# A change to a kernel

A Trainium2 kernel in raw Bass. Each change is traced through the code before it is run; then its result is given, and at the end why.

## The inputs

From the reference program:

~~~python
kernel_name = 'mk_gnn_resnorm_d4_gnn_r8_548fa7'
~~~

The reference program's inputs, by name, type and shape:

~~~text
x: float32 [6250, 128]
src: int32 [106250]
dst: int32 [106250]
edge_type_4: int32 [106250]
L0_gnn_W_proj: float32 [128, 128]
L0_gnn_a_src: float32 [1, 4, 32]
L0_gnn_a_tgt: float32 [1, 4, 32]
L0_gnn_bias: float32 [128]
L1_gnn_W_msg: float32 [128, 128]
L1_gnn_W_self: float32 [128, 128]
L1_gnn_b_self: float32 [128]
L1_gnn_gamma: float32 [128]
L1_gnn_beta: float32 [128]
L2_gnn_w_i: float32 [128]
L2_gnn_w_j: float32 [128]
L3_gnn_weight: float32 [5, 128, 128]
L3_gnn_bias: float32 [5, 128]
~~~

## The kernel

This version passes the check below. Parts that the changes do not touch are left out, as marked.

~~~python
import numpy as np
from contextlib import ExitStack
import concourse.bass as bass
from concourse import mybir
FP = mybir.dt.float32
BF = mybir.dt.bfloat16
I32 = mybir.dt.int32
ALU = mybir.AluOpType
ACT = mybir.ActivationFunctionType
AXX = mybir.AxisListType.X
RMAX = bass.bass_isa.ReduceOp.max
ds = bass.ds
P = 128
N = 6250
E = 106250
D = 128
# ... lines 17 to 20 left out
NB = -(-N // P)
NP = NB * P
LAST = N - (NB - 1) * P
U = 8
RING = 4
K = -(-E // (P * U * RING)) * U * RING
GROUPS = K // U
LAPS = K // (U * RING)
FIRST = 3
CHUNKS = LAPS - FIRST
LEFT = CHUNKS * 2
AHEAD = U * RING
TG = -(-K // P)
KP = TG * P
W = 96
GP = P // U
WIDE = NP + W
# ... lines 38 to 61 left out
class Chain:
    def __init__(self, eng, sem, start=0):
        self.eng, self.sem, self.start, self.n = eng, sem, start, 0
    def step(self, ins):
        self.n += 1
        ins.then_inc(self.sem, 1)
        self.eng.wait_ge(self.sem, self.start + self.n)
# ... lines 69 to 71 left out
        self.turned = sem(f"{name}_n_turned")
        self.taken = sem(f"{name}_n_taken")
        self.x_in, self.x_used = sem(f"{name}_n_xin"), sem(f"{name}_n_xused")
        self.chain, self.part_chain = sem(f"{name}_n_chain"), sem(f"{name}_n_pchain")
        self.root_in, self.root_out = sem(f"{name}_n_rin"), sem(f"{name}_n_rout")
        self.inverted, self.scaled = sem(f"{name}_n_inv"), sem(f"{name}_n_scaled")
        self.rows_ready, self.stored = sem(f"{name}_n_rows"), sem(f"{name}_n_stored")
        self.rows_turned, self.copied = sem(f"{name}_n_rturned"), sem(f"{name}_n_copied")
        self.multiplied, self.kept = sem(f"{name}_n_mult"), sem(f"{name}_n_kept")
        self.self_out = sem(f"{name}_n_sout")
        self.parts, self.parts_out = sem(f"{name}_n_parts"), sem(f"{name}_n_pout")
def per(ap, n):
    return ap.unsqueeze(len(ap.shape)).to_broadcast([*ap.shape, n])
def times(ap, n):
    return ap.unsqueeze(1).to_broadcast([ap.shape[0], n, *ap.shape[1:]])
def build(nc, x, xT, src, dst, etype, w_proj, a_src, a_tgt, bias0, w_msgT, w_selfT, b_self,
# ... lines 88 to 90 left out
    with ctx:
        def sb(name, shape, dt=FP):
            return ctx.enter_context(nc.sbuf_tensor(name, shape, dt))
        def sem(name):
            return nc.alloc_semaphore(name=name)
# ... lines 96 to 105 left out
        MASKD = dram("run_mask", (KP * P,), BF)
# ... lines 107 to 113 left out
        T3 = dram("table3", (R * NP, D))
        SPILL = dram("rows_ahead", (GROUPS, P, U * (D + 2)))
        IDX3D = dram("index3", (P, KP), I32)
        RUNS = dram("running_max", ((K + U) * P, D))
# ... lines 118 to 120 left out
        X = XBUF[:, 0:NP].rearrange("p (b f) -> p b f", f=D)
        BIG = sb("BIG", [P, H * WIDE])
        ACC = BIG[:, 0:WIDE]
        HS = BIG[:, WIDE:WIDE + NP].rearrange("p (b f) -> p b f", f=D)
        XB = BIG[:, 2 * WIDE:2 * WIDE + NP].rearrange("p (b f) -> p b f", f=D)
        AGG = XB
# ... lines 127 to 138 left out
        at = 2 * LW
# ... lines 140 to 150 left out
        IDX3 = BIG[:, 4 * WIDE - KP:4 * WIDE].bitcast(I32)
        LO = BIG[:, 3 * WIDE + 9 * P:3 * WIDE + 9 * P + KP]
        RELROW = sb("RELROW", [P, KP])
# ... lines 154 to 168 left out
        BASE = sb("BASE", [1, TG * GP], I32)
# ... lines 170 to 176 left out
        IOTA = sb("IOTA", [P, P])
        IDENT = sb("IDENT", [P, P])
# ... lines 179 to 182 left out
        EPS = sb("EPS", [P, 1])
# ... lines 184 to 188 left out
        HAS = sb("HAS", [P, NB])
        ENDF = sb("ENDF", [P, NB])
        ENDI = sb("ENDI", [P, NB], I32)
# ... lines 192 to 195 left out
        G = sb("G", [P, RING, U, D + H])
        IC = sb("IC", [P, RING * U], I32)
        SEL = sb("SEL", [P, 2, U, W])
# ... lines 199 to 204 left out
        GW = sb("GW", [P, 2, U, D])
# ... lines 206 to 216 left out
        PS = [ctx.enter_context(nc.psum_tensor(f"PS{i}", [P, 512], FP)) for i in range(8)]
# ... lines 218 to 225 left out
        def pass_wait(eng):
            eng.sem_inc(passed, 1)
# ... lines 228 to 247 left out
            order = sb("order", [TG, GP])
# ... lines 249 to 405 left out
        def table0():
# ... lines 407 to 423 left out
            ROWI, STARTI, NEXTI = (BIG[:, at + 16 + i * LB3:at + 16 + (i + 1) * LB3].bitcast(I32) for i in range(3))
# ... lines 425 to 549 left out
        def first_indices(rows, ready):
            a.copy(IC[:], rows[:, 0:AHEAD]).then_inc(ready, RING)
# ... lines 552 to 555 left out
        def gather_group(pool, table, width, b, gathered):
            for u in range(U):
                pool.indirect_dma_start(
                    out=G[:, b, u, 0:width], out_offset=None, in_=table,
                    in_offset=bass.IndirectOffsetOnAxis(
                        ap=IC[:, b * U + u:b * U + u + 1], axis=0)).then_inc(gathered[b], 16)
# ... lines 562 to 588 left out
        def window(eng, reg):
            return eng.snap(reg, min_val=0, max_val=NP)
        def add_window(dve, w, q, sum_chain, before, den_chain=None):
# ... lines 592 to 602 left out
        def load_turn(sp, reg, pss, turn, table, n, placed_rows, terms, row_in, win_in, slots=range(RING)):
# ... lines 604 to 672 left out
        def not_counted(eng):
            return eng.value_load(FLAG[0:1, 8:9], min_val=0, max_val=1) > 0
        def is_counted(eng):
            return eng.value_load(FLAG[0:1, 8:9], min_val=0, max_val=1) < 1
# ... lines 677 to 707 left out
        def turn_rows(pe, S, n, nb, kept=False):
# ... lines 709 to 887 left out
        def edges0():
# ... lines 889 to 983 left out
            STEPS = 7
# ... lines 985 to 1075 left out
                def _(pool):
                    gather_rows(pool, T0, D + H, ic_ready, opened, gathered, rows_used, 0)
# ... lines 1078 to 1240 left out
                def _(sp):
                    with sp.If(out_of_order(sp, 5)):
                        with sp.Fori(0, CHUNKS) as n:
                            load_x(sp, S, n, n * 2)
                        sp.wait_ge(S.x_in, 16 * CHUNKS)
                    sp.nop()
# ... lines 1247 to 1267 left out
                def _(pool):
                    with pool.If(out_of_order(pool, 5)):
                        pool.wait_ge(red_in, 1)
                        g.partition_all_reduce(SC[:, 1:2], SC[:, 0:1], P, RMAX).then_inc(red_out, 1)
                    pool.nop()
# ... lines 1273 to 1305 left out
                def _(sp):
                    whole = NB - 1 - LEFT
                    sp.dma_start(XIN[0:LAST, whole * P:(whole + 1) * P], x[(NB - 1) * P:N]).then_inc(tail, 16)
                    sp.dma_start(rows(XIN, whole),
                                 x[LEFT * P:(NB - 1) * P].rearrange("(b p) f -> p b f", p=P)).then_inc(S.x_in, 16)
                    sp.wait_ge(tail, 16)
# ... lines 1312 to 1421 left out
                def _(pool):
                    with pool.If(not_counted(pool)):
                        gather_rows(pool, T1, D, ic_ready, opened, gathered, pe_done, 2)
                    pool.nop()
# ... lines 1426 to 1543 left out
            def step(l):
                return begins.get(l), begins.get(l - 1), begins.get(l - 2)
# ... lines 1546 to 1788 left out
                def _(pe):
                    start_pe(pe, S)
                    messages(pe, S, 0, nb)
                    turn_rows(pe, S, 0, nb)
                    scores(pe, S, 0, nb)
                @block.gpsimd
                def _(pool):
                    pool.wait_ge(red_in, 1)
                    g.partition_all_reduce(SC[:, 8:10], SC[:, 0:2], P, RMAX).then_inc(red_out, 1)
# ... lines 1798 to 1849 left out
                def _(act):
                    with act.If(act.value_load(FLAG[0:1, 2:3], min_val=0, max_val=1) > 0):
                        with act.Fori(0, K) as tile:
                            act.wait_ge(read, tile + 1)
                            a.copy(IC[:, 0:1], SRC[:, ds(tile, 1)]).then_inc(ic_ready, 1)
                    act.nop()
# ... lines 1856 to 2056 left out
        def edges2v_wide():
# ... lines 2058 to 2064 left out
            STEPS = 6
# ... lines 2066 to 2093 left out
                def _(pool):
                    with pool.If(pool.value_load(FLAG[0:1, 3:4], min_val=0, max_val=1) > 0):
                        gather_rows(pool, V2, 2, ic_ready, opened, gathered, rows_used, 0)
# ... lines 2097 to 2160 left out
        def edges2v_near():
# ... lines 2162 to 2169 left out
            L, STEPS = U * P, 8
            PLACE = GF[:, 0:2 * L].rearrange("p (q u n) -> p q u n", q=2, u=U)
# ... lines 2172 to 2341 left out
        def edges2():
# ... lines 2343 to 2347 left out
            STEPS = 2
            with nc.Block() as block:
                @block.sync
                def _(sp):
                    with sp.If(is_general(sp)):
                        load_weights3(sp, w_in)
                        sp.wait_ge(w_in, 48)
                    sp.nop()
# ... lines 2356 to 2367 left out
                def _(pool):
                    with pool.If(is_general(pool)):
                        gather_rows(pool, T2, D, ic_ready, opened, gathered, pe_done, 2)
                    pool.nop()
# ... lines 2372 to 2426 left out
        def layer2():
# ... lines 2428 to 2440 left out
            L, STEPS, TURNS, PAIRS = U * P, 8, 2, GROUPS // 2
            ESTEPS = 5
            PLACE = BIG[:, WIDE:WIDE + 2 * L].rearrange("p (q u n) -> p q u n", q=2, u=U)
# ... lines 2444 to 2463 left out
            PICKED = 56
# ... lines 2465 to 2529 left out
            with nc.Block() as block:
                @block.sync
                def _(sp):
                    with sp.If(is_streamed(sp)):
# ... lines 2534 to 2539 left out
                        sp.dma_start(LOB[:, 0, :], LOD[0:L].unsqueeze(0).to_broadcast([P, L])).then_inc(lo_in[0], 16)
# ... lines 2541 to 2554 left out
                        sp.wait_ge(S.stored, 32 * CHUNKS + 32)
                    sp.nop()
                def act_sums(act, first, end, fetch0):
                    with act.Fori(first, end) as lap:
                        for h in range(2):
                            turn = lap * 2 + h
                            for b in range(RING):
# ... lines 2562 to 2570 left out
                                for u in range(U):
                                    ins = a.activation(PLACE[:, q, u, :],
                                                       PS[3 + 2 * q + u // 4][:, (u % 4) * P:(u % 4 + 1) * P],
                                                       ACT.Copy, scale=WE[:, q, u, 0:1])
                                ins.then_inc(place_copied, 1)
# ... lines 2576 to 2611 left out
                def gather_turns(pool, first, end, table, width):
                    with pool.Fori(first, end) as turn:
                        for b in range(RING):
                            pool.wait_ge(ic_ready, edge(turn, b) + 1)
                            pool.wait_ge(kept_rows[b], turn * 16 + 16)
                            pass_wait(pool)
                            for u in range(U):
                                pool.indirect_dma_start(
                                    out=GS[:, b, u, 0:width], out_offset=None, in_=table,
                                    in_offset=bass.IndirectOffsetOnAxis(
                                        ap=IC[:, b * U + u:b * U + u + 1], axis=0)).then_inc(gathered[b], 16)
                @block.gpsimd
                def _(pool):
                    with pool.If(is_streamed(pool)):
                        gather_turns(pool, 0, PICKED // RING, T2, D)
                        gather_turns(pool, PICKED // RING, LAPS, T2C, C)
                    pool.nop()
# ... lines 2629 to 2638 left out
                def pe_group(pe, turn, b):
# ... lines 2640 to 2644 left out
                    pe.wait_ge(sel_ready, i + 1)
                    pe.wait_ge(landed[b], turn * 16 + 16)
                    pe.wait_ge(added, i + 1)
# ... lines 2648 to 2710 left out
                def place_hot(dve, count, q):
                    dve.wait_ge(lo_in[q], count)
                    v.tensor_scalar(LOT[:, q, :], LOB[:, q, :], PART[:, 0:1], None, ALU.is_equal).then_inc(lo_hot, 1)
                def dve_group(dve, regs, turn, b):
                    i, q = edge(turn, b), b % 2
                    k, k8 = i * U, (i + 1) * U
                    picked = i < PICKED
# ... lines 2718 to 2734 left out
                    v.tensor_tensor(SEL[:, q], SEL[:, q], per(WEP[:, q], W), ALU.mult).then_inc(sel_ready, 1)
# ... lines 2736 to 2738 left out
                    dve.sem_inc(added, 1)
# ... lines 2740 to 2753 left out
                def _(dve):
                    regs = [dve.alloc_register(f"y_base{q}") for q in range(2)]
                    with dve.If(is_streamed(dve)):
                        ce = Chain(dve, zeroed)
                        v.memset(ACC[:], 0.0).then_inc(acc_chain, 1)
# ... lines 2759 to 2774 left out
                        dve.sem_inc(added, 1)
# ... lines 2776 to 2826 left out
        def again2():
            S = Node(sem, "a2")
            with nc.Block() as block:
                @block.sync
                def _(sp):
                    with sp.If(is_general(sp)):
# ... lines 2833 to 2835 left out
                        sp.wait_ge(S.stored, 32 * CHUNKS + 32)
                    sp.nop()
                @block.scalar
                def _(act):
                    with act.If(is_general(act)):
                        start_acts(act, S)
                        with act.Fori(0, CHUNKS) as n:
                            copy_sums(act, S, n, n * 2, 2, False)
                            root(act, S, n + 1, 2)
                            write_rows(act, S, n, n * 2, 2, X, False)
# ... lines 2846 to 2848 left out
                def _(pe):
                    with pe.If(is_general(pe)):
                        start_pe(pe, S)
                        with pe.Fori(0, CHUNKS) as n:
# ... lines 2853 to 2857 left out
                def _(dve):
                    with dve.If(is_general(dve)):
                        start_dve(dve, S)
                        dve.sem_inc(S.kept, 1)
                        with dve.Fori(0, CHUNKS) as n:
# ... lines 2863 to 2866 left out
        def rest2():
            S = Node(sem, "r2")
            idx_in = sem("r2_idx")
            nb = NB - LEFT
            with nc.Block() as block:
                @block.sync
                def _(sp):
                    sp.dma_start(IDX3, IDX3D).then_inc(idx_in, 16)
                    sp.sem_inc(S.stored, 32)
                    store_rows3(sp, S, 0, LEFT, nb)
                    sp.wait_ge(S.stored, 32 + 16 * nb)
                    sp.wait_ge(idx_in, 16)
                @block.scalar
                def _(act):
                    start_acts(act, S)
                    copy_sums(act, S, 0, LEFT, nb, False)
                    root(act, S, 1, nb)
                    write_rows(act, S, 0, LEFT, nb, X, False)
                    copy_turned(act, S, 0, nb)
                @block.tensor
                def _(pe):
                    start_pe(pe, S)
                    turn_sums(pe, S, 0, nb, False)
                    turn_rows(pe, S, 0, nb)
                    relations(pe, S, 0, nb)
                @block.vector
                def _(dve):
                    start_dve(dve, S)
                    dve.sem_inc(S.kept, 1)
                    mix_weighted(dve, S, 0, LEFT, nb)
                    scales(dve, S, 1, 0, nb)
                    keep_relations(dve, S, 0, LEFT, nb)
        def edges3():
            ic_ready, turned, scanned = sem("e3_ic"), sem("e3_turned"), sem("e3_scanned")
            back, copied, zeroed = sem("e3_back"), sem("e3_copied"), sem("e3_zeroed")
            gathered = [sem(f"e3_gathered{b}") for b in range(RING)]
            mask_in, stored = [sem("e3_mask0"), sem("e3_mask1")], [sem("e3_stored0"), sem("e3_stored1")]
            chain = sem("e3_chain")
            L = U * P
            MB = BIG[:, 3 * WIDE:3 * WIDE + L].bitcast(BF).rearrange("p (q e) -> p q e", q=2)
            RM = GW[:].rearrange("p q u f -> p q (u f)")
            RB = BIG[:, 3 * WIDE + L:3 * WIDE + 3 * L].rearrange("p (q u f) -> p q u f", q=2, u=U)
            groups_out = RUNS.rearrange("(i u p) f -> p i u f", u=U, p=P)
# ... lines 2910 to 2956 stand in the diff
                                           RM[:, q, u * P:(u + 1) * P], IDENT[:])
# ... lines 2958 to 2999 stand in the diff
            got = [sem(f"f_got{c}") for c in range(-(-NB // 4))]
            chain, root_in, root_out, scaled = sem("f_chain"), sem("f_rin"), sem("f_rout"), sem("f_scaled")
            inverted, written, stored = sem("f_inverted"), sem("f_written"), sem("f_stored")
            MO = GF[:, 0:NB * 8].rearrange("p (b f) -> p b f", f=8)
            B6 = GF[:, NB * 8:NB * 14].rearrange("p (b f) -> p b f", f=6)
            parts = [(c, c * 4, min(NB, c * 4 + 4)) for c in range(len(got))]
# ... lines 3006 to 3015 stand in the diff
                    dve.wait_ge(inverted, c + 1)
                    v.scalar_tensor_tensor(MO[:, b0:b1, 3], MO[:, b0:b1, 4], -1.0, MO[:, b0:b1, 2], ALU.mult,
# ... lines 3018 to 3073 stand in the diff
            nc.all_engine_barrier()
def kernel(x, src, dst, edge_type_4, L0_gnn_W_proj, L0_gnn_a_src, L0_gnn_a_tgt, L0_gnn_bias, L1_gnn_W_msg,
           L1_gnn_W_self, L1_gnn_b_self, L1_gnn_gamma, L1_gnn_beta, L2_gnn_w_i, L2_gnn_w_j, L3_gnn_weight,
           L3_gnn_bias):
    import concourse.bacc as bacc
    from concourse.bass_utils import run_bass_kernel_spmd
    x = np.asarray(x)
    row = lambda y: np.asarray(y).reshape(1, -1)
    arrays = {
        "x": x, "xT": x.T, "src": src, "dst": dst, "etype": edge_type_4, "w_proj": L0_gnn_W_proj,
        "a_src": row(L0_gnn_a_src), "a_tgt": row(L0_gnn_a_tgt), "bias0": row(L0_gnn_bias),
        "w_msgT": np.asarray(L1_gnn_W_msg).T, "w_selfT": np.asarray(L1_gnn_W_self).T, "b_self": row(L1_gnn_b_self),
        "gamma": row(L1_gnn_gamma), "beta": row(L1_gnn_beta), "w_i": row(L2_gnn_w_i).T, "w_j": row(L2_gnn_w_j).T,
# ... lines 3087 to 3092 left out
    args["out"] = nc.dram_tensor("out", (N, D), FP, kind="ExternalOutput").ap()
    build(nc, **args)
    return run_bass_kernel_spmd(nc, [arrays], core_ids=[0]).results[0]["out"]
~~~

## The check

Each version is built for the chip and then run in the instruction-level simulator with its race detector on. The run must end, and the outputs must be finite and agree with the reference within bounds. A version can fail by a data race, a semaphore race, a deadlock, NaN or inf, wrong values, a read of memory that it has not written, or a refusal by the build. The simulator fills memory that was never written with NaN and refuses most reads of bytes that still belong to an earlier tile.

## Change 1, to the kernel above

~~~diff
--- before.py
+++ after.py
@@ -2910,47 +2910,53 @@
             with nc.Block() as block:
                 @block.scalar
                 def _(act):
-                    first_indices(IDX3, ic_ready)
-                    act.sem_inc(copied, 2)
-                    with act.Fori(0, LAPS) as turn:
-                        for b in range(RING):
-                            i, q = turn * RING + b, 1 - b % 2
-                            k = act.snap(turn * AHEAD + (b * U + AHEAD), min_val=AHEAD, max_val=K + AHEAD - U)
-                            act.wait_ge(turned, i + 1)
-                            a.copy(IC[:, b * U:(b + 1) * U], IDX3[:, ds(k, U)]).then_inc(ic_ready, 1)
-                            act.wait_ge(back, i + 2)
-                            act.wait_ge(stored[q], (turn * 2 + b // 2) * 16 + 16)
-                            a.copy(RB[:, q, 0:4, :], PS[4 + 2 * q][:].rearrange("p (u f) -> p u f", u=4))
-                            a.copy(RB[:, q, 4:8, :], PS[5 + 2 * q][:].rearrange("p (u f) -> p u f", u=4)).then_inc(copied, 1)
-                    act.wait_ge(back, GROUPS + 2)
-                    act.wait_ge(stored[1], (LAPS * 2) * 16 + 16)
-                    a.copy(RB[:, 1, 0:4, :], PS[6][:].rearrange("p (u f) -> p u f", u=4))
-                    a.copy(RB[:, 1, 4:8, :], PS[7][:].rearrange("p (u f) -> p u f", u=4)).then_inc(copied, 1)
+                    with act.If(not_counted(act)):
+                        first_indices(IDX3, ic_ready)
+                        act.sem_inc(copied, 2)
+                        with act.Fori(0, LAPS) as turn:
+                            for b in range(RING):
+                                i, q = turn * RING + b, 1 - b % 2
+                                k = act.snap(turn * AHEAD + (b * U + AHEAD), min_val=AHEAD, max_val=K + AHEAD - U)
+                                act.wait_ge(turned, i + 1)
+                                a.copy(IC[:, b * U:(b + 1) * U], IDX3[:, ds(k, U)]).then_inc(ic_ready, 1)
+                                act.wait_ge(back, i + 2)
+                                act.wait_ge(stored[q], (turn * 2 + b // 2) * 16 + 16)
+                                a.copy(RB[:, q, 0:4, :], PS[4 + 2 * q][:].rearrange("p (u f) -> p u f", u=4))
+                                a.copy(RB[:, q, 4:8, :], PS[5 + 2 * q][:].rearrange("p (u f) -> p u f", u=4)).then_inc(copied, 1)
+                        act.wait_ge(back, GROUPS + 2)
+                        act.wait_ge(stored[1], (LAPS * 2) * 16 + 16)
+                        a.copy(RB[:, 1, 0:4, :], PS[6][:].rearrange("p (u f) -> p u f", u=4))
+                        a.copy(RB[:, 1, 4:8, :], PS[7][:].rearrange("p (u f) -> p u f", u=4)).then_inc(copied, 1)
+                    act.nop()
                 @block.gpsimd
                 def _(pool):
-                    with pool.Fori(0, LAPS) as turn:
-                        for b in range(RING):
-                            pool.wait_ge(ic_ready, turn * RING + b + 1)
-                            pass_wait(pool)
-                            gather_group(pool, T3, D, b, gathered)
+                    with pool.If(not_counted(pool)):
+                        with pool.Fori(0, LAPS) as turn:
+                            for b in range(RING):
+                                pool.wait_ge(ic_ready, turn * RING + b + 1)
+                                pass_wait(pool)
+                                gather_group(pool, T3, D, b, gathered)
+                    pool.nop()
                 @block.sync
                 def _(sp):
-                    sp.sem_inc(stored[0], 16)
-                    sp.sem_inc(stored[1], 16)
-                    sp.wait_ge(zeroed, 1)
-                    with sp.Fori(0, LAPS) as turn:
-                        for b in range(RING):
-                            i, q = turn * RING + b, 1 - b % 2
-                            sp.wait_ge(scanned, i + 1)
-                            sp.dma_start(MB[:, b % 2, :], MASKD[ds(turn * (RING * L) + b * L, L)].unsqueeze(0)
-                                         .to_broadcast([P, L])).then_inc(mask_in[b % 2], 16)
-                            sp.wait_ge(copied, i + 3)
-                            sp.dma_start(groups_out[:, ds(i, 1), :, :].rearrange("p i u f -> p (i u) f"),
-                                         RB[:, q]).then_inc(stored[q], 16)
-                    sp.wait_ge(copied, GROUPS + 3)
-                    sp.dma_start(groups_out[:, GROUPS, :, :], RB[:, 1]).then_inc(stored[1], 16)
-                    sp.wait_ge(stored[0], LAPS * 2 * 16 + 16)
-                    sp.wait_ge(stored[1], LAPS * 2 * 16 + 32)
+                    with sp.If(not_counted(sp)):
+                        sp.sem_inc(stored[0], 16)
+                        sp.sem_inc(stored[1], 16)
+                        sp.wait_ge(zeroed, 1)
+                        with sp.Fori(0, LAPS) as turn:
+                            for b in range(RING):
+                                i, q = turn * RING + b, 1 - b % 2
+                                sp.wait_ge(scanned, i + 1)
+                                sp.dma_start(MB[:, b % 2, :], MASKD[ds(turn * (RING * L) + b * L, L)].unsqueeze(0)
+                                             .to_broadcast([P, L])).then_inc(mask_in[b % 2], 16)
+                                sp.wait_ge(copied, i + 3)
+                                sp.dma_start(groups_out[:, ds(i, 1), :, :].rearrange("p i u f -> p (i u) f"),
+                                             RB[:, q]).then_inc(stored[q], 16)
+                        sp.wait_ge(copied, GROUPS + 3)
+                        sp.dma_start(groups_out[:, GROUPS, :, :], RB[:, 1]).then_inc(stored[1], 16)
+                        sp.wait_ge(stored[0], LAPS * 2 * 16 + 16)
+                        sp.wait_ge(stored[1], LAPS * 2 * 16 + 32)
+                    sp.nop()
                 def turn_back(pe, q):
                     for u in range(U):
                         last = t.transpose(PS[4 + 2 * q + u // 4][:, (u % 4) * P:(u % 4 + 1) * P],
@@ -2958,42 +2964,46 @@
                     last.then_inc(back, 1)
                 @block.tensor
                 def _(pe):
-                    pe.sem_inc(back, 1)
-                    with pe.Fori(0, LAPS) as turn:
-                        for b in range(RING):
-                            i, q = turn * RING + b, b % 2
-                            pe.wait_ge(gathered[b], turn * (16 * U) + 16 * U)
-                            pe.wait_ge(scanned, i + 1)
-                            for u in range(U):
-                                last = t.transpose(PS[2 * q + u // 4][:, (u % 4) * P:(u % 4 + 1) * P],
-                                                   G[:, b, u, 0:D], IDENT[:])
-                            last.then_inc(turned, 1)
-                            pe.wait_ge(scanned, i + 2)
-                            pe.wait_ge(copied, i + 1)
-                            turn_back(pe, 1 - q)
-                    pe.wait_ge(scanned, GROUPS + 2)
-                    pe.wait_ge(copied, GROUPS + 1)
-                    turn_back(pe, 1)
+                    with pe.If(not_counted(pe)):
+                        pe.sem_inc(back, 1)
+                        with pe.Fori(0, LAPS) as turn:
+                            for b in range(RING):
+                                i, q = turn * RING + b, b % 2
+                                pe.wait_ge(gathered[b], turn * (16 * U) + 16 * U)
+                                pe.wait_ge(scanned, i + 1)
+                                for u in range(U):
+                                    last = t.transpose(PS[2 * q + u // 4][:, (u % 4) * P:(u % 4 + 1) * P],
+                                                       G[:, b, u, 0:D], IDENT[:])
+                                last.then_inc(turned, 1)
+                                pe.wait_ge(scanned, i + 2)
+                                pe.wait_ge(copied, i + 1)
+                                turn_back(pe, 1 - q)
+                        pe.wait_ge(scanned, GROUPS + 2)
+                        pe.wait_ge(copied, GROUPS + 1)
+                        turn_back(pe, 1)
+                    pe.nop()
                 @block.vector
                 def _(dve):
-                    v.memset(GW[:], 0.0).then_inc(chain, 1)
-                    dve.wait_ge(chain, 1)
-                    dve.sem_inc(scanned, 2)
-                    dve.sem_inc(zeroed, 1)
-                    with dve.Fori(0, LAPS) as turn:
-                        for b in range(RING):
-                            i, q = turn * RING + b, b % 2
-                            dve.wait_ge(turned, i + 1)
-                            dve.wait_ge(mask_in[q], (turn * 2 + b // 2) * 16 + 16)
-                            dve.wait_ge(back, i + 1)
-                            for h in range(2):
-                                before = RM[:, 1 - q, L - 1:L] if h == 0 else RM[:, q, L // 2 - 1:L // 2]
-                                dve.wait_ge(chain, i * 2 + h + 1)
-                                v.tensor_tensor_scan(RM[:, q, h * 512:(h + 1) * 512],
-                                                     MB[:, q, h * 512:(h + 1) * 512], PS[2 * q + h][:],
-                                                     before, ALU.min, ALU.max).then_inc(chain, 1)
-                            dve.wait_ge(chain, i * 2 + 3)
-                            dve.sem_inc(scanned, 1)
+                    with dve.If(not_counted(dve)):
+                        v.memset(GW[:], 0.0).then_inc(chain, 1)
+                        dve.wait_ge(chain, 1)
+                        dve.sem_inc(scanned, 2)
+                        dve.sem_inc(zeroed, 1)
+                        with dve.Fori(0, LAPS) as turn:
+                            for b in range(RING):
+                                i, q = turn * RING + b, b % 2
+                                dve.wait_ge(turned, i + 1)
+                                dve.wait_ge(mask_in[q], (turn * 2 + b // 2) * 16 + 16)
+                                dve.wait_ge(back, i + 1)
+                                for h in range(2):
+                                    before = RM[:, 1 - q, L - 1:L] if h == 0 else RM[:, q, L // 2 - 1:L // 2]
+                                    dve.wait_ge(chain, i * 2 + h + 1)
+                                    v.tensor_tensor_scan(RM[:, q, h * 512:(h + 1) * 512],
+                                                         MB[:, q, h * 512:(h + 1) * 512], PS[2 * q + h][:],
+                                                         before, ALU.min, ALU.max).then_inc(chain, 1)
+                                dve.wait_ge(chain, i * 2 + 3)
+                                dve.sem_inc(scanned, 1)
+                    dve.nop()
         def rows(ap, nb):
             return ap[:, 0:nb * P].rearrange("p (b f) -> p b f", f=D)
         def finish():
@@ -3006,10 +3016,12 @@
             with nc.Block() as block:
                 @block.gpsimd
                 def _(pool):
-                    for blk in range(NB):
-                        pool.indirect_dma_start(out=AGG[:, blk, :], out_offset=None, in_=RUNS,
-                                                in_offset=bass.IndirectOffsetOnAxis(ap=ENDI[:, blk:blk + 1], axis=0)
-                                                ).then_inc(got[blk // 4], 16)
+                    with pool.If(not_counted(pool)):
+                        for blk in range(NB):
+                            pool.indirect_dma_start(out=AGG[:, blk, :], out_offset=None, in_=RUNS,
+                                                    in_offset=bass.IndirectOffsetOnAxis(ap=ENDI[:, blk:blk + 1], axis=0)
+                                                    ).then_inc(got[blk // 4], 16)
+                    pool.nop()
                 def scale_part(dve, c, b0, b1):
                     dve.wait_ge(root_out, c + 1)
                     v.reciprocal(MO[:, b0:b1, 2], MO[:, b0:b1, 2]).then_inc(inverted, 1)
@@ -3018,56 +3030,298 @@
                                            ALU.mult).then_inc(scaled, 1)
                 @block.vector
                 def _(dve):
-                    ch = Chain(dve, chain)
-                    for c, b0, b1 in parts:
-                        A, Y = AGG[:, b0:b1, :], X[:, b0:b1, :]
-                        dve.wait_ge(got[c], 16 * (b1 - b0))
-                        ch.step(v.tensor_tensor(A, A, per(HAS[:, b0:b1], D), ALU.mult))
-                        ch.step(v.tensor_tensor(A, A, HS[:, b0:b1, :], ALU.add))
-                        ch.step(v.tensor_tensor(Y, Y, A, ALU.add))
-                        for blk in range(b0, b1):
-                            ins = v.bn_stats(B6[:, blk, :], X[:, blk, :])
-                        ch.step(ins)
-                        for blk in range(b0, b1):
-                            ins = v.bn_aggr(MO[:, blk, 4:6], B6[:, blk, :])
-                        ins.then_inc(root_in, 1)
-                        if c:
-                            scale_part(dve, *parts[c - 1])
-                    scale_part(dve, *parts[-1])
+                    with dve.If(not_counted(dve)):
+                        ch = Chain(dve, chain)
+                        for c, b0, b1 in parts:
+                            A, Y = AGG[:, b0:b1, :], X[:, b0:b1, :]
+                            dve.wait_ge(got[c], 16 * (b1 - b0))
+                            ch.step(v.tensor_tensor(A, A, per(HAS[:, b0:b1], D), ALU.mult))
+                            ch.step(v.tensor_tensor(A, A, HS[:, b0:b1, :], ALU.add))
+                            ch.step(v.tensor_tensor(Y, Y, A, ALU.add))
+                            for blk in range(b0, b1):
+                                ins = v.bn_stats(B6[:, blk, :], X[:, blk, :])
+                            ch.step(ins)
+                            for blk in range(b0, b1):
+                                ins = v.bn_aggr(MO[:, blk, 4:6], B6[:, blk, :])
+                            ins.then_inc(root_in, 1)
+                            if c:
+                                scale_part(dve, *parts[c - 1])
+                        scale_part(dve, *parts[-1])
+                    dve.nop()
                 @block.scalar
                 def _(act):
-                    for c, b0, b1 in parts:
-                        act.wait_ge(root_in, c + 1)
-                        a.activation(MO[:, b0:b1, 2], MO[:, b0:b1, 5], ACT.Sqrt, bias=EPS[:]).then_inc(root_out, 1)
-                        if c:
-                            act.wait_ge(scaled, c)
-                            _, p0, p1 = parts[c - 1]
-                            for blk in range(p0, p1):
-                                ins = a.activation(X[:, blk, :], X[:, blk, :], ACT.Identity, bias=MO[:, blk, 3:4],
-                                                   scale=MO[:, blk, 2:3])
-                            ins.then_inc(written, 1)
-                    act.wait_ge(scaled, len(parts))
-                    _, p0, p1 = parts[-1]
-                    for blk in range(p0, p1):
+                    with act.If(not_counted(act)):
+                        for c, b0, b1 in parts:
+                            act.wait_ge(root_in, c + 1)
+                            a.activation(MO[:, b0:b1, 2], MO[:, b0:b1, 5], ACT.Sqrt, bias=EPS[:]).then_inc(root_out, 1)
+                            if c:
+                                act.wait_ge(scaled, c)
+                                _, p0, p1 = parts[c - 1]
+                                for blk in range(p0, p1):
+                                    ins = a.activation(X[:, blk, :], X[:, blk, :], ACT.Identity, bias=MO[:, blk, 3:4],
+                                                       scale=MO[:, blk, 2:3])
+                                ins.then_inc(written, 1)
+                        act.wait_ge(scaled, len(parts))
+                        _, p0, p1 = parts[-1]
+                        for blk in range(p0, p1):
+                            ins = a.activation(X[:, blk, :], X[:, blk, :], ACT.Identity, bias=MO[:, blk, 3:4],
+                                               scale=MO[:, blk, 2:3])
+                        ins.then_inc(written, 1)
+                    act.nop()
+                @block.sync
+                def _(sp):
+                    with sp.If(not_counted(sp)):
+                        for c, b0, b1 in parts:
+                            sp.wait_ge(written, c + 1)
+                            if b1 < NB:
+                                sp.dma_start(out[b0 * P:b1 * P].rearrange("(b p) f -> p b f", p=P),
+                                             X[:, b0:b1, :]).then_inc(stored, 16)
+                            else:
+                                if b1 - 1 > b0:
+                                    sp.dma_start(out[b0 * P:(NB - 1) * P].rearrange("(b p) f -> p b f", p=P),
+                                                 X[:, b0:NB - 1, :]).then_inc(stored, 16)
+                                    sp.wait_ge(stored, 16 * c + 16)
+                                sp.dma_start(out[(NB - 1) * P:N], X[0:LAST, NB - 1, :]).then_inc(stored, 16)
+                        sp.wait_ge(stored, 16 * len(parts) + (16 if (NB - 1) % 4 else 0))
+                    sp.nop()
+        def edges3_ends():
+            ic_ready, turned, scanned, back = sem("e4_ic"), sem("e4_turned"), sem("e4_scanned"), sem("e4_back")
+            copied, sel_ready, picked, added = sem("e4_copied"), sem("e4_sel"), sem("e4_picked"), sem("e4_added")
+            gathered = [sem(f"e4_gathered{b}") for b in range(RING)]
+            mask_in, ends_in = [sem("e4_mask0"), sem("e4_mask1")], sem("e4_endsin")
+            zeroed, chain, end_chain, ends_ready = sem("e4_zeroed"), sem("e4_chain"), sem("e4_echain"), sem("e4_ends")
+            ends_turned = sem("e4_eturned")
+            sums_turned, taken, node_chain = sem("e4_sums"), sem("e4_taken"), sem("e4_nchain")
+            root_in, root_out, inverted = sem("e4_rin"), sem("e4_rout"), sem("e4_inv")
+            scaled, written, stored = sem("e4_scaled"), sem("e4_written"), sem("e4_stored")
+            L = U * P
+            MB = BIG[:, 3 * WIDE:3 * WIDE + L].bitcast(BF).rearrange("p (q e) -> p q e", q=2)
+            RM = GW[:].rearrange("p q u f -> p q (u f)")
+            RB = BIG[:, 3 * WIDE + L:3 * WIDE + 3 * L].rearrange("p (q u f) -> p q u f", q=2, u=U)
+            at = 2 * WIDE
+            NEXT = BIG[:, at:at + KP // 2].bitcast(BF).rearrange("p (g e) -> p g e", e=P)
+            at += KP // 2
+            ENDROW = BIG[:, at:at + KP]
+            at += KP
+            ENDREL = BIG[:, at:at + KP]
+            at += KP
+            MO = BIG[:, at:at + NB * 8].rearrange("p (b f) -> p b f", f=8)
+            at += NB * 8
+            B6 = BIG[:, at:at + NB * 6].rearrange("p (b f) -> p b f", f=6)
+            FULL, REST = K // P, K % P
+            events = [(2 * n, 2) for n in range(CHUNKS)] + [(LEFT, NB - LEFT)]
+            def event(i, later):
+                n = (i - later) // RING - FIRST
+                return n if (i - later) % RING == 0 and 0 <= n < CHUNKS else None
+            with nc.Block() as block:
+                def load_mask(sp, i):
+                    if i >= 2:
+                        sp.wait_ge(scanned, i - 1)
+                    sp.dma_start(MB[:, i % 2, :], MASKD[i * L:(i + 1) * L].unsqueeze(0)
+                                 .to_broadcast([P, L])).then_inc(mask_in[i % 2], 16)
+                def store_out(sp, n):
+                    b0, nb = events[n]
+                    sp.wait_ge(written, n + 1)
+                    if b0 + nb < NB:
+                        sp.dma_start(out[b0 * P:(b0 + nb) * P].rearrange("(b p) f -> p b f", p=P),
+                                     X[:, b0:b0 + nb, :]).then_inc(stored, 16)
+                    else:
+                        sp.wait_ge(stored, 16 * n)
+                        sp.dma_start(out[b0 * P:(NB - 1) * P].rearrange("(b p) f -> p b f", p=P),
+                                     X[:, b0:NB - 1, :]).then_inc(stored, 16)
+                        sp.dma_start(out[(NB - 1) * P:N], X[0:LAST, NB - 1, :]).then_inc(stored, 16)
+                @block.sync
+                def _(sp):
+                    with sp.If(is_counted(sp)):
+                        sp.dma_start(NEXT[:, 0:FULL, :], MASKD[1:1 + FULL * P * P]
+                                     .rearrange("(g p e) -> p g e", p=P, e=P)).then_inc(ends_in, 16)
+                        sp.dma_start(NEXT[0:REST, FULL, :], MASKD[1 + FULL * P * P:1 + K * P]
+                                     .rearrange("(p e) -> p e", e=P)).then_inc(ends_in, 16)
+                        for i in range(GROUPS):
+                            load_mask(sp, i)
+                            n = event(i, 3)
+                            if n is not None:
+                                store_out(sp, n)
+                        store_out(sp, CHUNKS - 1)
+                        store_out(sp, CHUNKS)
+                        sp.wait_ge(stored, 16 * len(events) + 16)
+                    sp.nop()
+                @block.gpsimd
+                def _(pool):
+                    with pool.If(is_counted(pool)):
+                        with pool.Fori(0, LAPS) as turn:
+                            for b in range(RING):
+                                pool.wait_ge(ic_ready, turn * RING + b + 1)
+                                pass_wait(pool)
+                                gather_group(pool, T3, D, b, gathered)
+                    pool.nop()
+                def spread(act, n):
+                    b0, nb = events[n]
+                    act.wait_ge(root_in, n + 1)
+                    a.activation(MO[:, b0:b0 + nb, 2], MO[:, b0:b0 + nb, 5], ACT.Sqrt, bias=EPS[:]).then_inc(root_out, 1)
+                def write_out(act, n):
+                    b0, nb = events[n]
+                    act.wait_ge(scaled, n + 1)
+                    for blk in range(b0, b0 + nb):
                         ins = a.activation(X[:, blk, :], X[:, blk, :], ACT.Identity, bias=MO[:, blk, 3:4],
                                            scale=MO[:, blk, 2:3])
                     ins.then_inc(written, 1)
-                @block.sync
-                def _(sp):
-                    for c, b0, b1 in parts:
-                        sp.wait_ge(written, c + 1)
-                        if b1 < NB:
-                            sp.dma_start(out[b0 * P:b1 * P].rearrange("(b p) f -> p b f", p=P),
-                                         X[:, b0:b1, :]).then_inc(stored, 16)
-                        else:
-                            if b1 - 1 > b0:
-                                sp.dma_start(out[b0 * P:(NB - 1) * P].rearrange("(b p) f -> p b f", p=P),
-                                             X[:, b0:NB - 1, :]).then_inc(stored, 16)
-                                sp.wait_ge(stored, 16 * c + 16)
-                            sp.dma_start(out[(NB - 1) * P:N], X[0:LAST, NB - 1, :]).then_inc(stored, 16)
-                    sp.wait_ge(stored, 16 * len(parts) + (16 if (NB - 1) % 4 else 0))
+                def copy_back(act, i):
+                    q = i % 2
+                    act.wait_ge(back, i + 1)
+                    if i >= 2:
+                        act.wait_ge(picked, i - 1)
+                    a.copy(RB[:, q, 0:4, :], PS[4][:].rearrange("p (u f) -> p u f", u=4))
+                    a.copy(RB[:, q, 4:8, :], PS[5][:].rearrange("p (u f) -> p u f", u=4)).then_inc(copied, 1)
+                @block.scalar
+                def _(act):
+                    with act.If(is_counted(act)):
+                        first_indices(IDX3, ic_ready)
+                        for i in range(GROUPS + 1):
+                            if i < GROUPS:
+                                b = i % RING
+                                act.wait_ge(turned, i + 1)
+                                a.copy(IC[:, b * U:(b + 1) * U],
+                                       IDX3[:, (i + RING) * U:(i + RING + 1) * U]).then_inc(ic_ready, 1)
+                            if i >= 1:
+                                copy_back(act, i - 1)
+                            if event(i, 1) is not None:
+                                spread(act, event(i, 1))
+                            if event(i, 2) is not None:
+                                write_out(act, event(i, 2))
+                        spread(act, CHUNKS)
+                        write_out(act, CHUNKS)
+                    act.nop()
+                def turn_in(pe, i):
+                    b, q = i % RING, i % 2
+                    pe.wait_ge(gathered[b], i // RING * (16 * U) + 16 * U)
+                    if i >= 2:
+                        pe.wait_ge(scanned, i - 1)
+                    for u in range(U):
+                        last = t.transpose(PS[2 * q + u // 4][:, (u % 4) * P:(u % 4 + 1) * P], G[:, b, u, 0:D], IDENT[:])
+                    last.then_inc(turned, 1)
+                def turn_back(pe, i):
+                    q = i % 2
+                    pe.wait_ge(scanned, i + 1)
+                    if i >= 1:
+                        pe.wait_ge(copied, i)
+                    for u in range(U):
+                        last = t.transpose(PS[4 + u // 4][:, (u % 4) * P:(u % 4 + 1) * P],
+                                           RM[:, q, u * P:(u + 1) * P], IDENT[:])
+                    last.then_inc(back, 1)
+                def pick(pe, i):
+                    q = i % 2
+                    pe.wait_ge(copied, i + 1)
+                    pe.wait_ge(sel_ready, i + 1)
+                    if i >= 1:
+                        pe.wait_ge(added, i)
+                    for u in range(U):
+                        last = t.matmul(PS[6][:, 0:W], RB[:, q, u, :], SEL[:, q, u, :], start=u == 0, stop=u == U - 1)
+                    last.then_inc(picked, 1)
+                def turn_nodes(pe, n, windows):
+                    b0, nb = events[n]
+                    pe.wait_ge(added, windows)
+                    if n >= 1:
+                        pe.wait_ge(taken, n)
+                    for j in range(nb):
+                        last = t.transpose(PS[7][:, j * P:(j + 1) * P], ACC[:, (b0 + j) * P:(b0 + j + 1) * P], IDENT[:])
+                    last.then_inc(sums_turned, 1)
+                @block.tensor
+                def _(pe):
+                    with pe.If(is_counted(pe)):
+                        pe.wait_ge(ends_ready, 1)
+                        for g0, g1, bank in ((0, 4, 6), (4, TG, 7)):
+                            for grp in range(g0, g1):
+                                last = t.transpose(PS[bank][:, (grp - g0) * P:(grp - g0 + 1) * P],
+                                                   ENDROW[:, grp * P:(grp + 1) * P], IDENT[:])
+                        last.then_inc(ends_turned, 1)
+                        for i in range(GROUPS + 1):
+                            if i < GROUPS:
+                                turn_in(pe, i)
+                            if i >= 1:
+                                turn_back(pe, i - 1)
+                            if i < GROUPS and event(i, 0) is not None:
+                                turn_nodes(pe, event(i, 0), i - 1)
+                            if i >= 1:
+                                pick(pe, i - 1)
+                        turn_nodes(pe, CHUNKS, GROUPS)
+                    pe.nop()
+                def select_ends(dve, i):
+                    if i >= 2:
+                        dve.wait_ge(picked, i - 1)
+                    v.tensor_tensor(SEL[:, i % 2], times(IOTA[:, 0:W], U), per(ENDREL[:, i * U:(i + 1) * U], W),
+                                    ALU.is_equal).then_inc(sel_ready, 1)
+                def scan(dve, i):
+                    q = i % 2
+                    dve.wait_ge(turned, i + 1)
+                    dve.wait_ge(mask_in[q], i // 2 * 16 + 16)
+                    if i >= 2:
+                        dve.wait_ge(back, i - 1)
+                    for h in range(2):
+                        before = RM[:, 1 - q, L - 1:L] if h == 0 else RM[:, q, L // 2 - 1:L // 2]
+                        dve.wait_ge(chain, i * 2 + h + 1)
+                        v.tensor_tensor_scan(RM[:, q, h * 512:(h + 1) * 512], MB[:, q, h * 512:(h + 1) * 512],
+                                             PS[2 * q + h][:], before, ALU.min, ALU.max).then_inc(chain, 1)
+                    dve.wait_ge(chain, i * 2 + 3)
+                    dve.sem_inc(scanned, 1)
+                def add_ends(dve, reg, i):
+                    dve.wait_ge(picked, i + 1)
+                    if i >= 1:
+                        dve.wait_ge(added, i)
+                    w = window(dve, reg)
+                    v.tensor_tensor(ACC[:, ds(w, W)], ACC[:, ds(w, W)], PS[6][:, 0:W], ALU.add).then_inc(added, 1)
+                def mix_best(dve, cn, n):
+                    b0, nb = events[n]
+                    Y = X[:, b0:b0 + nb, :]
+                    dve.wait_ge(sums_turned, n + 1)
+                    cn.step(v.tensor_tensor(Y, rows(PS[7], nb), Y, ALU.add))
+                    dve.sem_inc(taken, 1)
+                    cn.step(v.tensor_tensor(Y, Y, HS[:, b0:b0 + nb, :], ALU.add))
+                    for blk in range(b0, b0 + nb):
+                        ins = v.bn_stats(B6[:, blk, :], X[:, blk, :])
+                    cn.step(ins)
+                    for blk in range(b0, b0 + nb):
+                        ins = v.bn_aggr(MO[:, blk, 4:6], B6[:, blk, :])
+                    ins.then_inc(root_in, 1)
+                def scale(dve, n):
+                    b0, nb = events[n]
+                    dve.wait_ge(root_out, n + 1)
+                    v.reciprocal(MO[:, b0:b0 + nb, 2], MO[:, b0:b0 + nb, 2]).then_inc(inverted, 1)
+                    dve.wait_ge(inverted, n + 1)
+                    v.scalar_tensor_tensor(MO[:, b0:b0 + nb, 3], MO[:, b0:b0 + nb, 4], -1.0, MO[:, b0:b0 + nb, 2],
+                                           ALU.mult, ALU.mult).then_inc(scaled, 1)
+                @block.vector
+                def _(dve):
+                    regs = [dve.alloc_register(f"e4_base{q}") for q in range(2)]
+                    with dve.If(is_counted(dve)):
+                        ce, cn = Chain(dve, end_chain), Chain(dve, node_chain)
+                        v.memset(NEXT[REST:P, FULL, :], 1.0)
+                        v.memset(GW[:], 0.0).then_inc(chain, 1)
+                        ce.step(v.tensor_scalar(ENDROW, RELROW[:], 1.0, None, ALU.add))
+                        dve.wait_ge(ends_in, 32)
+                        ce.step(v.scalar_tensor_tensor(ENDROW, NEXT.rearrange("p g e -> p (g e)"), 0.0, ENDROW,
+                                                       ALU.is_lt, ALU.mult))
+                        dve.sem_inc(ends_ready, 1)
+                        dve.wait_ge(ends_turned, 1)
+                        v.tensor_scalar(ENDREL[:, 0:4 * P], PS[6][:], -1.0, None, ALU.add)
+                        ce.step(v.tensor_scalar(ENDREL[:, 4 * P:KP], PS[7][:, 0:KP - 4 * P], -1.0, None, ALU.add))
+                        ce.step(v.memset(ACC[:], 0.0))
+                        for i in range(GROUPS + 1):
+                            if event(i, 2) is not None:
+                                scale(dve, event(i, 2))
+                            if i < GROUPS:
+                                dve.reg_load([regs[i % 2]], BASE[0:1, i:i + 1])
+                                select_ends(dve, i)
+                                scan(dve, i)
+                            if i >= 1:
+                                add_ends(dve, regs[(i - 1) % 2], i - 1)
+                            if i < GROUPS and event(i, 0) is not None:
+                                mix_best(dve, cn, event(i, 0))
+                        mix_best(dve, cn, CHUNKS)
+                        scale(dve, CHUNKS)
+                    dve.nop()
         for stage in (edge_lists, table0, exact0, edges0, again0, rest0, edges1, edges1_counted, again1, rest1, exact2, edges2v_wide,
-                      edges2v_near, scale_rows, edges2, layer2, again2, rest2, edges3, exact3, finish):
+                      edges2v_near, scale_rows, edges2, layer2, again2, rest2, edges3, exact3, finish, edges3_ends):
             before = nc.snapshot_sems()
             stage()
             nc.clear_and_free_semaphores(nc.allocated_since(before))
~~~

### Trace

1. Hunks in order.
- edges3: all five engine bodies go under `If(not_counted(...))` followed by a `nop`. Buffers, banks PS0-PS7 and counts are as before.
- finish: its gather, vector, scalar and sync bodies get the same guard.
- New stage edges3_ends, guarded by `is_counted`: new `e4_*` semaphores; views NEXT, ENDROW, ENDREL, MO, B6 in BIG from 2*WIDE; MB and RB in BIG from 3*WIDE; ACC in BIG from 0; banks PS0-PS7; DRAM MASKD, T3 and out.
- The stage list gains `edges3_ends` after `finish`.

2. Constants. NB = 49 and NP = 6272. K = ceil(106250/4096)*32 = 26*32 = 832. GROUPS = 104, LAPS = 26, CHUNKS = 23, LEFT = 46. TG = 7, KP = 896, WIDE = 6368, L = 1024, FULL = 6, REST = 64. `events` holds 24 entries: (0,2) to (44,2), then (46,3).

3. Guards of the old stages. Every engine reads the same `FLAG[0:1, 8:9]`, and the tests `> 0` and `< 1` are complementary on 0..1. All engines of a block therefore enter together. Closed.

4. Space in BIG. From 2*WIDE: 448 + 896 + 896 + 392 + 294 = 2926 words, below 6368. MB takes words 0..1023 after 3*WIDE and RB 1024..3071, while IDX3 starts at 6368-896 = 5472. HS in region 1 and ACC in region 0 stay clear of these. No overlap.

5. NEXT. `MASKD[1:1 + FULL * P * P]` fills six groups. The rest is 1+98304 to 1+106496, which is 8192 = 64*128 elements, for partitions 0..63. The memset `NEXT[REST:P, FULL, :]` covers partitions 64..127 of group 6, disjoint from the DMAs. `ends_in` reaches 32 before the read. The last index, 106496, is inside KP*P = 114688; its writer and RELROW's writer are left out.

6. End selection. `is_lt 0` times (RELROW+1), transposed, minus 1 gives the relative row at run ends and -1 elsewhere. PS[6] holds 4 groups = 512 columns and PS[7] holds 3 = 384. PE waits `ends_ready` 1; DVE waits `ends_turned` 1. `pick(0)` writes PS[6] only after `sel_ready` 1, which follows DVE's reads. Closed.

7. Does the pipeline reuse a slot early? At i = 0, turn_in fills PS0/1, and scan waits turned 1, mask_in[0] 16 and chain 1 from the GW memset. At i = 2, turn_in waits scanned 1, select_ends waits picked 1, and scan waits back 1. At i = 50, turn_in(50) waits scanned 49, turn_back(49) waits scanned 50 and copied 49, and copy_back(49) waits back 50 and picked 48. At i = 104, only turn_back(103), copy_back(103), pick(103) and add_ends(103) run. PS[6] is held by `added` i before pick and `picked` i+1 before the add. Each reuse has its wait.

8. Indices. Act's last copy takes IDX3 columns 856:864 of 896. Group i+4's gather waits ic_ready i+5, incremented after turned i+1, so G is free. Mask loads i and i+2 share a semaphore, but load i+2 waits scanned i+1, so mask i has landed by then.

9. Node chunks. event(12,0) = 0 and event(100,0) = 22. turn_nodes(0) waits added 11 and reads ACC columns 0..255. add_ends(11) waits picked 12, which PE issues after those transposes; the Trainium skill's tensor page says matmuls complete in program order. For n = 22, 99 groups = 101376 edges have been added, against about 5888*17 = 100096 needed. The order is sound and the expected coverage is enough.

10. Can the events deadlock? DVE mixes chunk 0 at i = 12; act spreads at 13; DVE scales at 14 before scan(14); act writes at 14 after back 14, which needs scan(13), not scan(14). Sync stores at i = 15 after mask 15 is issued. No cycle appears.

11. Which stores does sync issue at the end? The loop is `for i in range(GROUPS)` with `n = event(i, 3)`. i = 15 gives (12//4)-3 = 0. i = 51 gives 12-3 = 9. The last trip, i = 103, gives 100%4 = 0 and 100//4-3 = 22, and 22 < 23 holds. So `store_out(sp, 22)` runs inside the loop. The next line after the loop is `store_out(sp, CHUNKS - 1)`, again n = 22.

12. Is anything between the two? Each waits `written` 23. The first already met that, so the second passes at once. b0 = 44 and nb = 2: 46 < 49 takes the first branch, which has no wait on `stored`. Both DMAs write `out[5632:5888]`. The DMA page of the Trainium skill says two DMAs through the same engine or queue are not ordered, and only the completion semaphore orders them. Two unordered writes meet the same DRAM bytes; equal data does not remove the race.

13. The counts also shift. Before store_out(23), 24 stores have been issued, 384 in increments, while it waits 16*23 = 368. After two more the total is 416, while the final wait is 16*24+16 = 400. Either wait can pass with a DMA in flight, and the semaphores are then cleared. This is a semaphore hazard met later than the double write.

14. Weighing. Slots, PSUM handoffs and values hold on the printed lines. The duplicated store of chunk 22 happens on every schedule of the counted path. Its second DMA races the first on `out` before the short waits on `stored` are reached. The forecast is a data race, with a semaphore race second.

Verdict before the run: it fails with a data race (chance of passing: 9 in 100).

### Result

The version failed with a data race.

~~~text
RaceCondition: Single-core race (core 0)
WRITE(out) without proper synchronization with prior op WRITE(out) that updates e4_stored to 368, but this WRITE only waited on e4_stored >= 352 since its last clear or decrement (3406 increments before that are not counted). Both are SDMA packets (numbered per (queue, engine) ring, over the whole run, in the order their producers registered them): prior is packets on HWDGE queue of SP (qSPDynamicHW) engines 0,1,2,3,4,5,6,7,8,9,10,11,12,13,14,15 (#1226 on engine 0); current is packets on HWDGE queue of SP (qSPDynamicHW) engines 0,1,2,3,4,5,6,7,8,9,10,11,12,13,14,15 (#1227 on engine 0): same ri [cut]
Prior Instruction I-30503 :  SP DMACopy wait:S[e4_written]>=23 out=[dt.float32@out_set+720896:[[128, 128], [16384, 2], [1, 128]]] in=[dt.float32@XBUF_set+5632:[[6368, 128], [128, 2], [1, 128]]] queue=qSPDynamicHW mode=Copy oob_is_err=True cce_op=AluOpType.bypass single_packet=False ant_dge_precooked=True  update:S[e4_stored]+=16
Current Instruction I-30505 :  SP DMACopy wait:S[e4_written]>=23 out=[dt.float32@out_set+720896:[[128, 128], [16384, 2], [1, 128]]] in=[dt.float32@XBUF_set+5632:[[6368, 128], [128, 2], [1, 128]]] queue=qSPDynamicHW mode=Copy oob_is_err=True cce_op=AluOpType.bypass single_packet=False ant_dge_precooked=True  update:S[e4_stored]+=16
~~~

## Trying a fix

Step 11 found this. The message's two SP writes, I-30503 and I-30505, both wait `e4_written` 23 and both write `out_set+720896`, which is row 5632: chunk 22 twice. The repair must drop the later call, since `event(103, 3)` already stores that chunk.

~~~diff
--- before.py
+++ after.py
@@ -3143,5 +3143,4 @@
                             if n is not None:
                                 store_out(sp, n)
-                        store_out(sp, CHUNKS - 1)
                         store_out(sp, CHUNKS)
                         sp.wait_ge(stored, 16 * len(events) + 16)
~~~

The loop issues 23 stores, chunks 0 to 22, for 368. `store_out(sp, CHUNKS)` then waits exactly 16*23 = 368, and its two stores bring 400, the final wait. No rows of `out` are written twice and no increment stays uncounted. The risk left is in what the race hid: the last chunk of three blocks, and wrong values from the left-out window bases or the coverage of early chunks, which the run had not yet compared. Chance of passing: 88 in 100.

The patched version passed the check.

The pass confirms that one call for chunk 22 was surplus and that no second fault stopped this input in the simulator; the patched version was not run on a chip. The patch cures the fault and gives up no overlap. "The repair must drop the later call" is too strong: keeping that call and skipping n = CHUNKS - 1 in the loop would also store chunk 22 once.

## Why change 1 failed

Two writes to the same bytes of `out` need the first one complete before the second is issued, for instance by a wait on its completion semaphore between them. By the Trainium skill's DMA page, one queue does not order two DMAs. Before the change `finish` was the stage that stored these rows, and its loop over `parts` stored each block range once, with no store issued after that loop.

On a chip the blamed pair copies the same unchanged X bytes, so that pair alone leaves right data. The surplus 16 lets the final wait for 400 pass with a store unfinished; whether that would spoil a run is not run.

The trace in hindsight. The forecast was right. Step 11 decided it, and step 12 showed no wait on `stored` between the two stores. Step 13's counts recount to 384 against 368 and 416 against 400. That second fault is not reported, and the patched version lacks it, with exactly 368 and 400. The passing result settles, for this input in the simulator, the doubts of steps 5, 7 and 10 on mask contents, slots and events. Step 5 rested on left-out writers of MASKD and RELROW, step 9 on an assumed 17 edges per node.

To carry over. When the last pipeline events are drained after an unrolled loop, evaluate the event function at the loop's last trip to see which are already issued, and compare the total of DMA increments with each wait.
